# Schedule of the attention phase and its hand-over to the expert phase: the two early expert steps removed, and the first block's exponentials and probability transposes issued sooner

A Trainium2 kernel in raw Bass, reviewed for correctness before it was run.

## The reference

~~~python
import numpy as np
import jax
import jax.numpy as jnp
def _softmax(x, axis=-1):
    return jax.nn.softmax(x, axis=axis)
def _gelu(x):
    return jax.nn.gelu(x, approximate=True)
def _silu(x):
    return jax.nn.silu(x)
def _sigmoid(x):
    return jax.nn.sigmoid(x)
def _layernorm(x, axis=-1, eps=1e-05):
    m = jnp.mean(x, axis=axis, keepdims=True)
    v = jnp.var(x, axis=axis, keepdims=True)
    return (x - m) / jnp.sqrt(v + eps)
def _scatter_add(tgt, idx, src, axis=0):
    return tgt.at[idx].add(src)
def _segment_sum(src, seg, n):
    return jax.ops.segment_sum(src, seg, n)
kernel_name = 'mk_metaformer_d1_conv_nchw256_r4_a75ec5'
def setup_inputs(seed: int=0):
    np.random.seed(seed)
    _w = jnp.asarray
    def _rec_inputs():
        import jax
        import jax.numpy as jnp
        _gk = jax.random.key(seed)
        x = 7.22e-05 + 1 * jax.random.normal(jax.random.fold_in(_gk, 1), (8, 64, 16, 16), jnp.float32)
        return x
    x = _rec_inputs()
    def _L0_conv_setup():
        import jax, jax.numpy as jnp
        import numpy as np
        key = jax.random.key(seed)
        ks = jax.random.split(key, 7)
        B, C, H, W = (8, 64, 16, 16)
        Ck, Cv, Co = (32, 32, 64)
        s = lambda fan_in: 1.0 / np.sqrt(fan_in)
        return {'x': jax.random.normal(ks[0], (B, C, H, W), dtype=jnp.float32), 'w_kq': jax.random.normal(ks[1], (Ck, C), dtype=jnp.float32) * s(C), 'b_kq': jax.random.normal(ks[2], (Ck,), dtype=jnp.float32) * s(C), 'w_v': jax.random.normal(ks[3], (Cv, C), dtype=jnp.float32) * s(C), 'b_v': jax.random.normal(ks[4], (Cv,), dtype=jnp.float32) * s(C), 'w_o': jax.random.normal(ks[5], (Co, Cv), dtype=jnp.float32) * s(Cv), 'b_o': jax.random.normal(ks[6], (Co,), dtype=jnp.float32) * s(Cv)}
    _L0_conv_all = _L0_conv_setup()
    _L0_conv_in = {k: v for k, v in _L0_conv_all.items() if k in ('w_kq', 'b_kq', 'w_v', 'b_v', 'w_o', 'b_o')}
    del _L0_conv_all
    def _L0_ffn_setup():
        import jax, jax.numpy as jnp
        import numpy as np
        N_EXPERTS = 8
        TOP_K = 2
        key = jax.random.key(seed)
        ks = jax.random.split(key, 5)
        B, T, C, E, H = (8, 512, 64, 8, 682)
        scale = 1.0 / np.sqrt(C)
        return {'x': jax.random.normal(ks[0], (B, T, C), dtype=jnp.float32), 'router_w': jax.random.normal(ks[1], (E, C), dtype=jnp.float32) * scale, 'w1': jax.random.normal(ks[2], (E, H, C), dtype=jnp.float32) * scale, 'w2': jax.random.normal(ks[3], (E, C, H), dtype=jnp.float32) * (1.0 / np.sqrt(H)), 'w3': jax.random.normal(ks[4], (E, H, C), dtype=jnp.float32) * scale}
    _L0_ffn_all = _L0_ffn_setup()
    _L0_ffn_in = {k: v for k, v in _L0_ffn_all.items() if k in ('router_w', 'w1', 'w2', 'w3')}
    del _L0_ffn_all
    return {'x': x, 'L0_conv_w_kq': _L0_conv_in['w_kq'], 'L0_conv_b_kq': _L0_conv_in['b_kq'], 'L0_conv_w_v': _L0_conv_in['w_v'], 'L0_conv_b_v': _L0_conv_in['b_v'], 'L0_conv_w_o': _L0_conv_in['w_o'], 'L0_conv_b_o': _L0_conv_in['b_o'], 'L0_ffn_router_w': _L0_ffn_in['router_w'], 'L0_ffn_w1': _L0_ffn_in['w1'], 'L0_ffn_w2': _L0_ffn_in['w2'], 'L0_ffn_w3': _L0_ffn_in['w3']}
def reference(x, L0_conv_w_kq, L0_conv_b_kq, L0_conv_w_v, L0_conv_b_v, L0_conv_w_o, L0_conv_b_o, L0_ffn_router_w, L0_ffn_w1, L0_ffn_w2, L0_ffn_w3):
    import jax
    import jax.numpy as jnp
    def _L0_conv_ref(x, w_kq, b_kq, w_v, b_v, w_o, b_o):
        import jax, jax.numpy as jnp
        import numpy as np
        B, C, H, W = x.shape
        N = H * W
        xf = x.reshape(B, C, N)
        kq = jnp.einsum('kc,bcn->bkn', w_kq, xf) + b_kq[None, :, None]
        v = jnp.einsum('vc,bcn->bvn', w_v, xf) + b_v[None, :, None]
        sim = jnp.einsum('bkn,bkm->bnm', kq, kq)
        attn = jax.nn.softmax(sim, axis=-1)
        ctx = jnp.einsum('bnm,bvm->bvn', attn, v)
        out = jnp.einsum('ov,bvn->bon', w_o, ctx) + b_o[None, :, None]
        return out.reshape(B, -1, H, W)
    def _L0_ffn_ref(x, router_w, w1, w2, w3):
        import jax, jax.numpy as jnp
        import numpy as np
        N_EXPERTS = 8
        TOP_K = 2
        B, T, C = x.shape
        flat = x.reshape(-1, C)
        logits = flat @ router_w.T
        probs = jax.nn.softmax(logits, axis=-1)
        topk_probs, topk_idx = jax.lax.top_k(probs, TOP_K)
        topk_probs = topk_probs / (jnp.sum(topk_probs, axis=-1, keepdims=True) + 1e-09)
        onehot = jax.nn.one_hot(topk_idx, N_EXPERTS, dtype=flat.dtype)
        gates = jnp.einsum('nk,nke->ne', topk_probs, onehot)
        h1 = jnp.einsum('nc,ehc->neh', flat, w1)
        h3 = jnp.einsum('nc,ehc->neh', flat, w3)
        h = jax.nn.silu(h1) * h3
        y = jnp.einsum('neh,ech->nec', h, w2)
        out = jnp.einsum('ne,nec->nc', gates, y)
        return out.reshape(B, T, C)
    def _gn(v, G=32, eps=1e-05):
        B_, C_, H_, W_ = v.shape
        g = v.reshape(B_, G, C_ // G, H_, W_)
        m = jnp.mean(g, axis=(2, 3, 4), keepdims=True)
        s = jnp.var(g, axis=(2, 3, 4), keepdims=True)
        return ((g - m) / jnp.sqrt(s + eps)).reshape(v.shape)
    def _ln_c(v, eps=1e-06):
        m = jnp.mean(v, axis=1, keepdims=True)
        s = jnp.var(v, axis=1, keepdims=True)
        return (v - m) / jnp.sqrt(s + eps)
    def _ln_t(v, eps=1e-05):
        m = jnp.mean(v, axis=-1, keepdims=True)
        s = jnp.var(v, axis=-1, keepdims=True)
        return (v - m) / jnp.sqrt(s + eps)
    def _to_tokens(v):
        B_, C_, H_, W_ = v.shape
        return v.reshape(B_, C_, H_ * W_).transpose(0, 2, 1)
    def _from_tokens(t, like):
        B_, C_, H_, W_ = like.shape
        return t.transpose(0, 2, 1).reshape(B_, C_, H_, W_)
    x = x + _L0_conv_ref(_ln_c(x), L0_conv_w_kq, L0_conv_b_kq, L0_conv_w_v, L0_conv_b_v, L0_conv_w_o, L0_conv_b_o)
    t = _to_tokens(x)
    t = t + _L0_ffn_ref(_ln_t(t), L0_ffn_router_w, L0_ffn_w1, L0_ffn_w2, L0_ffn_w3)
    x = _from_tokens(t, x)
    return x
_drawn_inputs = setup_inputs
def setup_inputs(seed=0):
    import zlib
    import numpy as np
    out = dict(_drawn_inputs(seed))
    spreads = {}
    factors = {'L0_conv_b_kq': 4.796}
    for name, (base, spread) in spreads.items():
        noise = np.random.default_rng([zlib.crc32(name.encode()), seed]).standard_normal(out[name].shape)
        drawn = base * np.exp(spread * noise) if base else spread * noise
        out[name] = jnp.asarray(drawn.astype(out[name].dtype))
    for name, factor in factors.items():
        out[name] = (out[name] * factor).astype(out[name].dtype)
    return out
~~~

## The kernel before

This version passed the check below.

Parts that the change does not touch are left out, as marked.

~~~python
from contextlib import ExitStack
import concourse.bass as bass
from concourse import mybir
F32 = mybir.dt.float32
F32R = mybir.dt.float32r
ALU = mybir.AluOpType
ACT = mybir.ActivationFunctionType
AX = mybir.AxisListType
B, C, N = 8, 64, 256
CK = 32
E, H = 8, 682
P = 128
TILES = B * N // P
BLK = 512
NBLK = B * N // BLK
TPB = BLK // P
BPB = BLK // N
PAIRS = E // 2
CHUNKS = -(-2 * H // P)
SEAM = H // P
SLOTS = SEAM + 1
PW = CHUNKS * P
STEPS = PAIRS * CHUNKS
EARLY = 2
LAG = 4
RING = 4
EPS = (1e-6, 1e-5)
ROT = 16
DVE_LO = (6, 11, 16, 22, 27, 33, 38, 43)
def metaformer(nc, x_tok, projections, value_output, b_o, w1_t, w3_t, w2_t, gates_dram, out):
    with ExitStack() as ctx:
        def sb(name, shape, dt=F32):
            return ctx.enter_context(nc.sbuf_tensor(name, shape, dt))
        def sem(name):
            return ctx.enter_context(nc.semaphore(name))
        bank = [ctx.enter_context(nc.psum_tensor(f"bank{i}", [P, BLK], F32)) for i in range(8)]
        ident = sb("ident", [P, P])
        order_val = sb("order_val", [P, E])
        neg_half = sb("neg_half", [P, TILES])
        ones_row = sb("ones_row", [1, P])
        w1_raw = sb("w1_raw", [P, 2, PW])
        w3_raw = sb("w3_raw", [P, 2, PW])
        w2_raw = sb("w2_raw", [P, 2, 2 * SLOTS, C])
        w1_split = sb("w1_split", [P, PAIRS, PW], F32R)
        w3_split = sb("w3_split", [P, PAIRS, PW], F32R)
# ... lines 46 to 76 left out
        gatesT = sb("gatesT", [P, P])
        act_sb = sb("act_sb", [P, 2, BLK])
        hid = sb("hid", [P, RING, BLK])
        hid_hi = sb("hid_hi", [P, RING, BLK], F32R)
        hid_lo = sb("hid_lo", [P, RING, BLK], F32R)
        gate_b = sb("gate_b", [P, 2, BLK])
        gated = sb("gated", [P, BLK])
# ... lines 84 to 86 left out
        x_lo = t_lo[:].rearrange("p (k n) -> p k n", n=BLK)
        probs = act_sb[:].rearrange("p r (i n) -> p r i n", n=N)
        kq_left, kq_right = hid_hi[:, 2:4, :], hid_lo[:, 2:4, :]
        xn = hid[:].rearrange("p r (t h c) -> p (r t) h c", h=2, c=C)
        wv, wo = vo[:, 0:2 * C], vo[:, 2 * C:3 * C]
        bk, bv = proj[:, CK + E:], vo[:, 3 * C:]
# ... lines 93 to 113 left out
        probsT_done = sem("probsT_done")
        probsT_copied = [sem("probsT_copied_dve"), sem("probsT_copied_act")]
        attn_done = sem("attn_done")
        sum_inverted = sem("sum_inverted")
# ... lines 118 to 126 left out
        w_hi_made, w_lo_made = sem("w_hi_made"), sem("w_lo_made")
        h1_done, h3_done = sem("h1_done"), sem("h3_done")
        silu_done = sem("silu_done")
        hid_done = sem("hid_done")
        hid_hi_made = sem("hid_hi_made")
        hid_lo_pool, hid_lo_dve = sem("hid_lo_pool"), sem("hid_lo_dve")
        hid_used = sem("hid_used")
# ... lines 134 to 140 left out
        S_BANK, PT_BANK, O_BANK, U_BANK = bank[0:2], bank[2:4], bank[4], bank[5]
        T_BANK, K_BANK = bank[6], bank[7]
        H1_BANK, H3_BANK, Y_BANK = bank[0:2], bank[2:4], bank[4:6]
        CONST_DMAS = 3
        RAW_DMAS = 5
        def tiles(k):
            return slice(TPB * k, TPB * (k + 1))
        def cols(k):
            return slice(BLK * k, BLK * (k + 1))
        def step_no(base, place):
            return base * STEPS + place
        def lo_wait(eng, base, place):
            blk, s = divmod(place, STEPS)
            n_dve = sum(d < s for d in DVE_LO)
# ... lines 155 to 159 left out
        FIRST = [CHUNKS * (e // 2) + SEAM * (e % 2) for e in range(E)]
        LAST = [f + SEAM for f in FIRST]
        ROUTE_AT = 4
        TURN_AT = ROUTE_AT + 5
        TRANSPOSE_T_AT = 15
        GATE_AT = {(l + LAG + 1 + (e == 1)) % STEPS: (e, (l + LAG + 1) // STEPS) for e, l in enumerate(LAST) if e}
        GATE_AT[13] = (0, 0)
        FOLD_AT, RESULT_AT = 11, 12
        TAIL = RESULT_AT + 1
# ... lines 169 to 178 left out
        def _(sp):
# ... lines 180 to 205 left out
            with sp.Fori(0, NBLK - 1) as blk:
                for e in range(E):
                    sp.wait_ge(y_gated, (blk + 1) * E + e - 1)
                    load_gate(blk + 1, e)
                    if e == 1:
                        sp.wait_ge(result_ready, blk + 1)
                        sp.dma_start(out[:, bass.ds(blk * BPB, BPB), :],
                                     tT[:, bass.ds(blk * BLK, BLK)].rearrange("c (b n) -> c b n", n=N)
                                     ).then_inc(stored, 16)
            sp.wait_ge(result_ready, NBLK)
            sp.dma_start(out[:, BPB * (NBLK - 1):, :],
                         tT[:, cols(NBLK - 1)].rearrange("c (b n) -> c b n", n=N)).then_inc(stored, 16)
            sp.wait_ge(stored, 16 * NBLK)
        @block.gpsimd
        def _(pool):
# ... lines 221 to 223 left out
            nc.gpsimd.affine_select(out=ident[:], in_=ident[:], compare_op=ALU.not_equal, fill=1.0, base=0,
                                    pattern=[[-1, P]], channel_multiplier=1).then_inc(consts_made, 1)
            nc.gpsimd.iota(order_val[:], pattern=[[-1, E]], base=E, channel_multiplier=0, allow_small_or_imprecise_dtypes=True
                          ).then_inc(consts_made, 1)
            def inverse_deviation(norm, k):
# ... lines 229 to 262 left out
            for q in range(1, PAIRS):
# ... lines 264 to 270 left out
                split_low_rest(q, NBLK + q + (q + 1 == PAIRS))
            def tick(base, place, first, tail):
                s = place % STEPS
                if s in DVE_LO or tail:
                    return
                n = step_no(base, place)
                pool.wait_ge(hid_hi_made, n + 1)
                if not (first and place < RING):
                    pool.wait_ge(hid_used, n - RING + 1)
                nc.gpsimd.tensor_tensor(hid_lo[:, s % RING, :], hid[:, s % RING, :],
                                        hid_hi[:, s % RING, :].bitcast(F32), ALU.subtract).then_inc(hid_lo_pool, 1)
            run_blocks(pool, tick)
        @block.scalar
        def _(act):
            def x_high(k):
                act.wait_ge(xT_done, k + 1)
                nc.scalar.copy(x_hi[:, k, :], T_BANK[:]).then_inc(x_hi_ready, 1)
            def kq_high(k):
                act.wait_ge(kq_done, k + 1)
                if k >= 2:
                    act.wait_ge(sim_done, BPB * (k - 1))
                nc.scalar.activation(kq_left[:, k % 2, :], K_BANK[:], ACT.Identity, bias=bk).then_inc(kq_hi_ready, 1)
            def kq_stack(k):
                act.wait_ge(kq_hi_ready, k + 1)
                for rows in (slice(0, CK), slice(2 * CK, 3 * CK)):
                    nc.scalar.copy(kq_right[rows, k % 2, :], kq_left[0:CK, k % 2, :]).then_inc(kq_stacked[0], 1)
            def u_copy(k):
                act.wait_ge(u_done, k + 1)
                nc.scalar.copy(u_sb[:, tiles(k), 0:C],
                               U_BANK[:, 0:TPB * C].rearrange("p (t c) -> p t c", c=C)).then_inc(u_copied, 1)
            def exponentials(b):
                act.wait_ge(max_ready, b + 1)
                if b >= 2:
                    act.wait_ge(probsT_done, b - 1)
                for i in range(2):
                    nc.scalar.activation(probs[:, b % 2, i, :], S_BANK[b % 2][:, N * i:N * (i + 1)], ACT.Exp,
                                         bias=neg_max[:, b, i:i + 1]).then_inc(probs_ready, 1)
            def probsT_copy(b):
                act.wait_ge(probsT_done, b + 1)
                if b >= 2:
                    act.wait_ge(attn_done, b - 1)
                nc.scalar.copy(probsT[:, b % 2, :, :], PT_BANK[b % 2][:]).then_inc(probsT_copied[1], 1)
            def t_high(k):
                act.wait_ge(tnT_done, k + 1)
                nc.scalar.copy(t_hi[:, cols(k)], T_BANK[:]).then_inc(hi_ready, 1)
            def split_high_w1(q):
                act.wait_ge(raw_loaded[q % 2], 16 * RAW_DMAS * (q // 2 + 1))
                nc.scalar.copy(w1_split[:, q, :], w1_raw[:, q % 2, :]).then_inc(w_hi_made, 1)
            def split_high_rest(q):
                nc.scalar.copy(w3_split[:, q, :], w3_raw[:, q % 2, :]).then_inc(w_hi_made, 1)
                nc.scalar.copy(w2_split[:, 2 * SLOTS * q:2 * SLOTS * (q + 1), 0, :],
                               w2_raw[:, q % 2, :, :]).then_inc(w_hi_made, 1)
            def silu(base, place, first):
                s, n = place % STEPS, step_no(base, place)
                act.wait_ge(h1_done, n + 1)
                if not (first and place < 2):
                    act.wait_ge(hid_done, n - 1)
                nc.scalar.activation(act_sb[:, s % 2, :], H1_BANK[s % 2][:], ACT.Silu).then_inc(silu_done, 1)
            x_high(0)
            act.wait_ge(consts_loaded, 16 * CONST_DMAS)
            kq_high(0)
            u_copy(0)
            kq_stack(0)
            split_high_w1(0)
            x_high(1)
            exponentials(0)
            exponentials(1)
            kq_high(1)
            u_copy(1)
            kq_stack(1)
            split_high_rest(0)
            for k in range(NBLK):
                probsT_copy(BPB * k + 1)
                if k + 1 == NBLK:
                    split_high_rest(k)
                else:
                    exponentials(BPB * (k + 1))
                    exponentials(BPB * (k + 1) + 1)
                if k + 2 < NBLK:
                    x_high(k + 2)
                if k + 2 < NBLK:
                    split_high_w1(k + 1)
                    kq_high(k + 2)
                    u_copy(k + 2)
                    kq_stack(k + 2)
                if k + 1 == NBLK:
                    for place in range(EARLY):
                        silu(0, place, first=True)
                if k >= 1:
                    t_high(k - 1)
                if k + 2 < NBLK:
                    split_high_rest(k + 1)
                elif k + 2 == NBLK:
                    split_high_w1(k + 1)
            def tick(base, place, first, tail):
                s = place % STEPS
                n = step_no(base, place)
                if not tail and not (first and place < EARLY):
                    silu(base, place, first)
                if place >= 1 and place <= STEPS or not tail and not (first and place == 0):
                    r = (s - 1) % RING
                    act.wait_ge(hid_done, n)
                    if not (first and place < RING + 1):
                        act.wait_ge(hid_used, n - RING)
                    nc.scalar.copy(hid_hi[:, r, :], hid[:, r, :]).then_inc(hid_hi_made, 1)
                if first and place == ROUTE_AT - 2:
                    t_high(NBLK - 1)
                if first and place == ROUTE_AT:
                    act.wait_ge(shifted, 1)
                    nc.scalar.activation(expo[:], picked[:], ACT.Exp).then_inc(exponents, 1)
                if s == TRANSPOSE_T_AT + 1 and not tail:
                    act.wait_ge(tT_done, base + place // STEPS + 1)
                    nc.scalar.copy(tT[:, bass.ds((base + place // STEPS) * BLK, BLK)],
                                   bank[7][0:C, :]).then_inc(tT_copied, 1)
                if s == FOLD_AT and not first and not (tail and place < STEPS):
                    act.wait_ge(acc_added, (base + place // STEPS) * (E - 1))
                    nc.scalar.copy(half[:], acc[C:P, :]).then_inc(half_moved, 1)
            run_blocks(act, tick)
        @block.vector
        def _(dve):
# ... lines 391 to 402 left out
            def normalise(norm, k, src, dst, done):
                dve.wait_ge(rstd_ready, NBLK * norm + k + 1)
                for t in range(TPB):
                    tile = TPB * k + t
                    ins = nc.vector.tensor_scalar(dst[:, t, :, :], src[:, tile:tile + 1, :].to_broadcast([P, 2, C]),
                                                  moments[:, norm, tile, 0:1], rstd[:, norm, tile:tile + 1],
                                                  ALU.subtract, ALU.mult)
                ins.then_inc(done, 1)
            def normalise_x(k):
                normalise(0, k, x_sb, xn[:, tiles(k), :, :], xn_ready)
            def t_statistics(k):
                dve.wait_ge(t_ready, TPB * (k + 1))
                statistics(1, k, t_sb)
            def normalise_t(k):
                if k >= 2:
                    dve.wait_ge(tnT_done, k - 1)
                normalise(1, k, t_sb, tn[:, k % 2, :, :, :], tn_ready)
            def x_low(k):
                dve.wait_ge(x_hi_ready, k + 1)
                nc.vector.tensor_tensor(x_lo[:, k, :], T_BANK[:], x_hi[:, k, :].bitcast(F32),
                                        ALU.subtract).then_inc(x_lo_ready, 1)
            def kq_low(k):
                dve.wait_ge(kq_hi_ready, k + 1)
                if k >= 2:
                    dve.wait_ge(sim_done, BPB * (k - 1))
                low = kq_left[2 * CK:P, k % 2, :]
                nc.vector.scalar_tensor_tensor(out=low, in0=K_BANK[2 * CK:P, :], scalar=bk[2 * CK:P],
# ... lines 430 to 432 left out
                for rows in (slice(CK, 2 * CK), slice(3 * CK, P)):
                    nc.vector.tensor_copy(kq_right[rows, k % 2, :], kq_left[2 * CK:3 * CK, k % 2, :]
                                          ).then_inc(kq_stacked[1], 1)
            def row_max(b):
                dve.wait_ge(sim_done, b + 1)
                nc.vector.tensor_reduce(neg_max[:, b, :], S_BANK[b % 2][:].rearrange("p (i n) -> p i n", n=N),
                                        AX.X, ALU.max, negate=True).then_inc(max_ready, 1)
            def probsT_copy(b):
                dve.wait_ge(probsT_done, b + 1)
                if b >= 2:
                    dve.wait_ge(attn_done, b - 1)
                nc.vector.tensor_copy(probsT[:, b % 2, :, :], PT_BANK[b % 2][:].rearrange("p (j n) -> p j n", n=N)
                                      ).then_inc(probsT_copied[0], 1)
            def residual(b):
                at = (b % BPB) * 2 * (C + 1)
                o = O_BANK[:, at:at + 2 * (C + 1)].rearrange("p (i c) -> p i c", c=C + 1)
                dve.wait_ge(attn_done, BPB * (b // BPB + 1))
                if b == 0:
                    dve.wait_ge(bias_added, 1)
                nc.vector.reciprocal(inv_sum[:, b, :], o[:, :, C]).then_inc(sum_inverted, 1)
                dve.wait_ge(sum_inverted, b + 1)
                for i in range(2):
                    nc.vector.scalar_tensor_tensor(out=t_sb[:, 2 * b + i, :], in0=o[:, i, 0:C],
                                                   scalar=inv_sum[:, b, i:i + 1], in1=x_bias[:, 2 * b + i, :],
                                                   op0=ALU.mult, op1=ALU.add).then_inc(t_ready, 1)
            def t_low(k):
                dve.wait_ge(hi_ready, k + 1)
                nc.vector.tensor_tensor(t_lo[:, cols(k)], T_BANK[:], t_hi[:, cols(k)].bitcast(F32),
                                        ALU.subtract).then_inc(lo_ready, 1)
            def logits_copy(k):
                dve.wait_ge(logits_done, k + 1)
                nc.vector.tensor_copy(logits[:, tiles(k), :],
# ... lines 465 to 469 left out
            def largest(scores, value, mask):
                chain(nc.vector.tensor_tensor(mask, scores, per_e(value), ALU.is_equal))
                chain(nc.vector.tensor_tensor(mask, mask, order_val[:].unsqueeze(1).to_broadcast([P, TILES, E]),
                                              ALU.mult))
                chain(nc.vector.tensor_reduce(code, mask, AX.X, ALU.max))
                chain(nc.vector.tensor_tensor(mask, mask, per_e(code), ALU.is_equal))
            def route(part):
                if part == 0:
                    largest(logits[:], top, is_top[:, 0])
                if part == 1:
                    chain(nc.vector.scalar_tensor_tensor(out=rest[:], in0=is_top[:, 0], scalar=-3e38, in1=logits[:],
                                                         op0=ALU.mult, op1=ALU.add))
                    chain(nc.vector.tensor_reduce(second, rest[:], AX.X, ALU.max))
                if part == 2:
                    largest(rest[:], second, is_top[:, 1])
                if part == 3:
                    chain(nc.vector.tensor_tensor(is_top[:, 0], is_top[:, 0], is_top[:, 1], ALU.add))
                    dve.wait_ge(exponents, 1)
                    chain(nc.vector.tensor_tensor(picked[:], is_top[:, 0], expo[:], ALU.mult))
                if part == 4:
                    nc.vector.tensor_reduce(chosen, picked[:], AX.X, ALU.add).then_inc(dve_step, 1)
                    steps[0] += 1
                    chain(nc.vector.tensor_reduce(total, expo[:], AX.X, ALU.add))
                    chain(nc.vector.scalar_tensor_tensor(out=share, in0=total, scalar=1e-9, in1=chosen,
                                                         op0=ALU.mult, op1=ALU.add))
                    chain(nc.vector.reciprocal(share, share))
                if part == 5:
                    nc.vector.tensor_tensor(gates[:].rearrange("p (t e) -> p t e", e=E), picked[:], per_e(share),
                                            ALU.mult).then_inc(gates_ready, 1)
            nc.vector.memset(ones_row[:], 1.0).then_inc(dve_consts, 1)
            nc.vector.memset(u_sb[:, :, C:C + 1], 1.0).then_inc(dve_consts, 1)
# ... lines 501 to 503 left out
            for whole, split in ((proj[:, 0:CK].unsqueeze(1).to_broadcast([P, P // CK, CK]), wk),
                                 (proj[:, CK:CK + E], router)):
                chain(nc.vector.tensor_copy(split[:], whole))
                nc.vector.tensor_tensor(split[C:P], whole[C:P], split[C:P].bitcast(F32),
                                        ALU.subtract).then_inc(dve_consts, 1)
            normalise_x(0)
            dve.wait_ge(wu_done, 1)
            chain(nc.vector.tensor_copy(wu[:], bank[0][:, 0:C]))
            nc.vector.tensor_tensor(wu[C:P, :], bank[0][C:P, 0:C], wu[C:P, :].bitcast(F32),
                                    ALU.subtract).then_inc(dve_consts, 1)
            dve.wait_ge(bias_done, 1)
            nc.vector.tensor_copy(bias[:], bank[1][:, 0:C]).then_inc(bias_copied, 1)
            x_low(0)
            dve.wait_ge(x_loaded[1], 16)
            statistics(0, 1, x_sb)
            kq_low(0)
            normalise_x(1)
            row_max(0)
            row_max(1)
            x_low(1)
            statistics(0, 2, x_sb)
            statistics(0, 3, x_sb)
            normalise_x(2)
            kq_low(1)
            def hidden(base, place, first):
                s, n = place % STEPS, step_no(base, place)
                dve.wait_ge(silu_done, n + 1)
                dve.wait_ge(h3_done, n + 1)
                if not (first and place < RING):
                    dve.wait_ge(hid_hi_made, n - RING + 1)
                    lo_wait(dve, base, place - RING)
                nc.vector.tensor_tensor(hid[:, s % RING, :], H3_BANK[s % 2][:], act_sb[:, s % 2, :],
                                        ALU.mult).then_inc(hid_done, 1)
            def last_block(place):
                if place == 0:
                    normalise_t(NBLK - 1)
                if place == ROUTE_AT - 2:
                    logits_copy(NBLK - 2)
                if place == ROUTE_AT - 2:
                    t_low(NBLK - 1)
                if place == ROUTE_AT - 1:
                    logits_copy(NBLK - 1)
                    dve.wait_ge(logits_copied, NBLK)
                    chain(nc.vector.tensor_reduce(top, logits[:], AX.X, ALU.max))
                    nc.vector.tensor_tensor(picked[:], logits[:], per_e(top), ALU.subtract).then_inc(shifted, 1)
                for part in {ROUTE_AT: (0, 1), ROUTE_AT + 1: (2,), ROUTE_AT + 2: (3, 4), ROUTE_AT + 3: (5,)}.get(place, ()):
                    route(part)
            for k in range(NBLK):
                probsT_copy(BPB * k)
                if k + 1 < NBLK:
                    row_max(BPB * (k + 1))
                    row_max(BPB * (k + 1) + 1)
                if k >= 2:
                    logits_copy(k - 2)
                if k >= 1:
                    normalise_t(k - 1)
                if k + 2 < NBLK:
                    x_low(k + 2)
                if k + 1 == NBLK:
                    for place in range(EARLY):
                        hidden(0, place, first=True)
                residual(BPB * k)
                residual(BPB * k + 1)
                t_statistics(k)
                if k + 2 < NBLK:
                    kq_low(k + 2)
                if k + 3 < NBLK:
                    normalise_x(k + 3)
                if k >= 1:
                    t_low(k - 1)
            def tick(base, place, first, tail):
                blk, s = divmod(place, STEPS)
                n = step_no(base, place)
                if not tail and not (first and place < EARLY):
                    hidden(base, place, first)
                if first:
                    last_block(place)
                if first and place == TURN_AT + 1:
                    dve.wait_ge(gates_turned, 1)
                    nc.vector.tensor_copy(gatesT[:], bank[6][:, 0:P]).then_inc(gatesT_ready, 1)
                if s == TRANSPOSE_T_AT - 2 and not tail:
                    if not first:
                        dve.wait_ge(tT_done, base + blk)
                    nc.vector.tensor_copy(t_stage[:], t_sb[:, bass.ds((base + blk) * TPB, TPB), :].unsqueeze(2)
                                          .to_broadcast([P, TPB, 2, C])).then_inc(t_staged, 1)
                s2 = (s - 2) % STEPS
                if s2 in DVE_LO and not (first and place < 2) and place - 2 < (STEPS if tail else 2 * STEPS):
                    dve.wait_ge(hid_hi_made, n - 1)
                    if not (first and place - 2 < RING):
                        dve.wait_ge(hid_used, n - 2 - RING + 1)
                    nc.vector.tensor_tensor(hid_lo[:, s2 % RING, :], hid[:, s2 % RING, :],
                                            hid_hi[:, s2 % RING, :].bitcast(F32), ALU.subtract
                                            ).then_inc(hid_lo_dve, 1)
                if s in GATE_AT:
                    e, late = GATE_AT[s]
                    of = blk - late
                    if of >= 0 and not (tail and of > 0):
                        ee = base * E + of * E + e
                        dve.wait_ge(hid_used, step_no(base, of * STEPS + LAST[e]) + 1)
                        dve.wait_ge(gate_loaded[e % 2], 16 * ((base + of) * (E // 2) + e // 2 + 1))
                        if e == 0:
                            if not first:
                                dve.wait_ge(result_ready, base + of)
                            nc.vector.tensor_tensor(acc[:], Y_BANK[e % 2][:], gate_b[:, e % 2, :],
                                                    ALU.mult).then_inc(y_gated, 1)
                        else:
                            if e > 1:
                                dve.wait_ge(acc_added, (base + of) * (E - 1) + e - 1)
                            nc.vector.tensor_tensor(gated[:], Y_BANK[e % 2][:], gate_b[:, e % 2, :],
                                                    ALU.mult).then_inc(y_gated, 1)
                            dve.wait_ge(y_gated, ee + 1)
                            nc.vector.tensor_tensor(acc[:], acc[:], gated[:], ALU.add).then_inc(acc_added, 1)
                if s in (FOLD_AT, RESULT_AT) and not first and not (tail and blk == 0):
                    res = tT[:, bass.ds((base + blk - 1) * BLK, BLK)]
                    if s == FOLD_AT:
# ... lines 619 to 627 left out
        def _(pe):
            def transpose_x(k):
# ... lines 630 to 634 left out
                ins.then_inc(xT_done, 1)
            def key_query(k):
                pe.wait_ge(x_hi_ready, k + 1)
                if k >= 1:
                    pe.wait_ge(kq_lo_ready, k)
                nc.tensor.matmul(K_BANK[:], wk[:], x_hi[:, k, :], start=True, stop=False)
                pe.wait_ge(x_lo_ready, k + 1)
                nc.tensor.matmul(K_BANK[:], wk[:], x_lo[:, k, :], start=False, stop=True).then_inc(kq_done, 1)
            def value_out(k):
                if k >= 1:
                    pe.wait_ge(u_copied, k)
                for t in range(TPB):
                    for part, ends in ((x_hi, (True, False)), (x_lo, (False, True))):
                        ins = nc.tensor.matmul(U_BANK[:, C * t:C * (t + 1)], part[:, k, P * t:P * (t + 1)],
                                               wu[:], start=ends[0], stop=ends[1])
                ins.then_inc(u_done, 1)
            def similarity(b):
                k, i0 = b // BPB, N * (b % BPB)
                pe.wait_ge(kq_stacked[0], 2 * (k + 1))
                pe.wait_ge(kq_stacked[1], 2 * (k + 1))
                if b >= 2:
                    pe.wait_ge(probs_ready, 2 * (b - 1))
                for i in range(2):
                    ins = nc.tensor.matmul(S_BANK[b % 2][:, N * i:N * (i + 1)],
                                           kq_left[:, k % 2, i0 + P * i:i0 + P * (i + 1)],
                                           kq_right[:, k % 2, i0:i0 + N], start=True, stop=True)
                ins.then_inc(sim_done, 1)
            def transpose_probs(b):
                pe.wait_ge(probs_ready, 2 * (b + 1))
                if b >= 2:
                    pe.wait_ge(probsT_copied[b % 2], b // 2)
                for i in range(2):
                    for j in range(2):
                        ins = nc.tensor.transpose(PT_BANK[b % 2][:, N * j + P * i:N * j + P * (i + 1)],
                                                  probs[:, b % 2, i, P * j:P * (j + 1)], ident[:])
                ins.then_inc(probsT_done, 1)
            def attend(b):
                at = (b % BPB) * 2 * (C + 1)
                pe.wait_ge(probsT_copied[b % 2], b // 2 + 1)
                pe.wait_ge(u_copied, b // BPB + 1)
                if b >= 2:
                    pe.wait_ge(t_ready, TPB * (b // BPB))
                for i in range(2):
                    for j in range(2):
# ... lines 679 to 682 left out
            def transpose_t(k):
# ... lines 684 to 689 left out
                ins.then_inc(tnT_done, 1)
            def route(k):
                pe.wait_ge(lo_ready, k + 1)
                pe.wait_ge(kq_lo_ready, NBLK)
                if k >= 1:
                    pe.wait_ge(logits_copied, k)
                for t in range(TPB):
                    own = slice(BLK * k + P * t, BLK * k + P * (t + 1))
                    for part, ends in ((t_hi, (True, False)), (t_lo, (False, True))):
                        ins = nc.tensor.matmul(K_BANK[:, E * t:E * (t + 1)], part[:, own], router[:],
                                               start=ends[0], stop=ends[1])
                ins.then_inc(logits_done, 1)
            pe.wait_ge(consts_loaded, 16 * CONST_DMAS)
            pe.wait_ge(consts_made, 3)
            pe.wait_ge(dve_consts, 2)
            nc.tensor.matmul(bank[0][:, 0:C], wv, wo, start=True, stop=True).then_inc(wu_done, 1)
            nc.tensor.matmul(bank[1][:, 0:C], bv.to_broadcast([CK, P]), wo, start=True, stop=False)
            nc.tensor.matmul(bank[1][:, 0:C], ones_row[:], bo[:], start=False, stop=True).then_inc(bias_done, 1)
            transpose_x(0)
            pe.wait_ge(dve_consts, 5)
            key_query(0)
            value_out(0)
            pe.wait_ge(bias_copied, 1)
            similarity(0)
            similarity(1)
            transpose_x(1)
            key_query(1)
            value_out(1)
            def up(base, place, first):
                blk, s = divmod(place, STEPS)
                n = step_no(base, place)
                q, j = divmod(s, CHUNKS)
                if place < STEPS and j == 0 and (first or base is NBLK - 1 or True):
                    pe.wait_ge(w_hi_made, 3 * (q + 1))
                    pe.wait_ge(w_lo_made, 3 * (q + 1))
                own = bass.ds((base + blk) * BLK, BLK)
                for split, banks, freed, done in ((w1_split, H1_BANK, silu_done, h1_done),
                                                  (w3_split, H3_BANK, hid_done, h3_done)):
                    w = split[:, q, P * j:P * (j + 1)]
                    if not (first and place < 2):
                        pe.wait_ge(freed, n - 1)
                    nc.tensor.matmul(banks[s % 2][:], w, t_hi[:, own], start=True, stop=False)
                    nc.tensor.matmul(banks[s % 2][:], w, t_lo[:, own], start=False, stop=True).then_inc(done, 1)
            for k in range(NBLK):
                transpose_probs(BPB * k)
                transpose_probs(BPB * k + 1)
                if k + 1 < NBLK:
                    similarity(BPB * (k + 1))
                    similarity(BPB * (k + 1) + 1)
                if k >= 2:
                    route(k - 2)
                if k + 2 < NBLK:
                    transpose_x(k + 2)
                if k + 1 == NBLK:
                    pe.wait_ge(probsT_copied[0], NBLK)
                    up(0, 0, first=True)
                attend(BPB * k)
                if k + 1 == NBLK and EARLY > 1:
                    pe.wait_ge(probsT_copied[1], NBLK)
                    up(0, 1, first=True)
                attend(BPB * k + 1)
                if k + 2 < NBLK:
                    key_query(k + 2)
                    value_out(k + 2)
                if k >= 1:
                    transpose_t(k - 1)
            def down(base, place, first):
                blk, s = divmod(place, STEPS)
                q, j = divmod(s, CHUNKS)
                pe.wait_ge(hid_hi_made, step_no(base, place) + 1)
                lo_wait(pe, base, place)
                slots = ([(0, j)] if j <= SEAM else []) + ([(1, j - SEAM)] if j >= SEAM else [])
                for side, slot in slots:
                    if slot == 0 and not (first and q == 0):
                        pe.wait_ge(y_gated, (base + blk) * E + 2 * q + side - 1)
                    w = w2_split[:, 2 * SLOTS * q + SLOTS * side + slot, :, :]
                    nc.tensor.matmul(Y_BANK[side][:], w, hid_hi[:, s % RING, :], start=(slot == 0), stop=False)
                    ins = nc.tensor.matmul(Y_BANK[side][:], w, hid_lo[:, s % RING, :], start=False,
                                           stop=(slot == SEAM))
                ins.then_inc(hid_used, 1)
            def tick(base, place, first, tail):
                blk, s = divmod(place, STEPS)
                if not tail and not (first and place < EARLY):
                    up(base, place, first)
                if first and place == ROUTE_AT - 3:
                    route(NBLK - 2)
                if first and place == ROUTE_AT - 2:
                    transpose_t(NBLK - 1)
                if first and place == ROUTE_AT - 1:
                    route(NBLK - 1)
                if first and place == TURN_AT:
                    pe.wait_ge(gates_ready, 1)
                    nc.tensor.transpose(bank[6][:, 0:P], gates[:], ident[:]).then_inc(gates_turned, 1)
                if s == TRANSPOSE_T_AT and not tail:
                    pe.wait_ge(t_staged, base + blk + 1)
                    if not first:
                        pe.wait_ge(tT_copied, base + blk)
                    for t in range(TPB):
                        ins = nc.tensor.transpose(bank[7][:, P * t:P * (t + 1)], t_stage[:, t, :, :], ident[:])
                    ins.then_inc(tT_done, 1)
                if place >= LAG and (not tail or place - LAG < STEPS):
                    down(base, place - LAG, first)
            run_blocks(pe, tick)
def kernel(**inputs):
# ... lines 794 to 805 left out
    arrays = {
        "x_tok": a["x"].reshape(B, C, N // P, P).transpose(3, 0, 2, 1).reshape(P, TILES, C),
        "projections": np.concatenate([np.tile(a["L0_conv_w_kq"].T, (2, 1)), np.tile(a["L0_ffn_router_w"].T, (2, 1)),
                                       np.tile(a["L0_conv_b_kq"], P // CK)[:, None]], axis=1),
# ... lines 810 to 818 left out
    args = [nc.dram_tensor(k, v.shape, F32, kind="ExternalInput").ap() for k, v in arrays.items()]
    out = nc.dram_tensor("out", (B, C, N), F32, kind="ExternalOutput").ap()
    gates_dram = nc.dram_tensor("gates_dram", (TILES * E, P), F32).ap()
# ... lines 822 to 825 left out
~~~

## The change

The version folds the two expert-FFN steps that were issued inside the last attention block back into the ordinary step loop, so each engine's `tick` handles every step from place 0 and `EARLY` disappears. In the prologue it moves work on the first two batches' attention forward. ScalarE takes both exponentials before it copies `x_high(1)`, and TensorE transposes those probabilities before `key_query(1)` and `value_out(1)`. The arithmetic is meant to stay the same; the issue order on ScalarE, VectorE and TensorE moves, and two TensorE waits are dropped.

~~~diff
--- before.py
+++ after.py
@@ -20,9 +20,8 @@
 SEAM = H // P
 SLOTS = SEAM + 1
 PW = CHUNKS * P
 STEPS = PAIRS * CHUNKS
-EARLY = 2
 LAG = 4
 RING = 4
 EPS = (1e-6, 1e-5)
 ROT = 16
@@ -319,23 +318,17 @@
             def split_high_rest(q):
                 nc.scalar.copy(w3_split[:, q, :], w3_raw[:, q % 2, :]).then_inc(w_hi_made, 1)
                 nc.scalar.copy(w2_split[:, 2 * SLOTS * q:2 * SLOTS * (q + 1), 0, :],
                                w2_raw[:, q % 2, :, :]).then_inc(w_hi_made, 1)
-            def silu(base, place, first):
-                s, n = place % STEPS, step_no(base, place)
-                act.wait_ge(h1_done, n + 1)
-                if not (first and place < 2):
-                    act.wait_ge(hid_done, n - 1)
-                nc.scalar.activation(act_sb[:, s % 2, :], H1_BANK[s % 2][:], ACT.Silu).then_inc(silu_done, 1)
             x_high(0)
             act.wait_ge(consts_loaded, 16 * CONST_DMAS)
             kq_high(0)
             u_copy(0)
             kq_stack(0)
             split_high_w1(0)
-            x_high(1)
             exponentials(0)
             exponentials(1)
+            x_high(1)
             kq_high(1)
             u_copy(1)
             kq_stack(1)
             split_high_rest(0)
@@ -352,11 +345,8 @@
                     split_high_w1(k + 1)
                     kq_high(k + 2)
                     u_copy(k + 2)
                     kq_stack(k + 2)
-                if k + 1 == NBLK:
-                    for place in range(EARLY):
-                        silu(0, place, first=True)
                 if k >= 1:
                     t_high(k - 1)
                 if k + 2 < NBLK:
                     split_high_rest(k + 1)
@@ -364,10 +354,13 @@
                     split_high_w1(k + 1)
             def tick(base, place, first, tail):
                 s = place % STEPS
                 n = step_no(base, place)
-                if not tail and not (first and place < EARLY):
-                    silu(base, place, first)
+                if not tail:
+                    act.wait_ge(h1_done, n + 1)
+                    if not (first and place < 2):
+                        act.wait_ge(hid_done, n - 1)
+                    nc.scalar.activation(act_sb[:, s % 2, :], H1_BANK[s % 2][:], ACT.Silu).then_inc(silu_done, 1)
                 if place >= 1 and place <= STEPS or not tail and not (first and place == 0):
                     r = (s - 1) % RING
                     act.wait_ge(hid_done, n)
                     if not (first and place < RING + 1):
@@ -524,17 +517,28 @@
             statistics(0, 2, x_sb)
             statistics(0, 3, x_sb)
             normalise_x(2)
             kq_low(1)
-            def hidden(base, place, first):
-                s, n = place % STEPS, step_no(base, place)
-                dve.wait_ge(silu_done, n + 1)
-                dve.wait_ge(h3_done, n + 1)
-                if not (first and place < RING):
-                    dve.wait_ge(hid_hi_made, n - RING + 1)
-                    lo_wait(dve, base, place - RING)
-                nc.vector.tensor_tensor(hid[:, s % RING, :], H3_BANK[s % 2][:], act_sb[:, s % 2, :],
-                                        ALU.mult).then_inc(hid_done, 1)
+            for k in range(NBLK):
+                probsT_copy(BPB * k)
+                if k + 1 < NBLK:
+                    row_max(BPB * (k + 1))
+                    row_max(BPB * (k + 1) + 1)
+                if k >= 2:
+                    logits_copy(k - 2)
+                if k >= 1:
+                    normalise_t(k - 1)
+                if k + 2 < NBLK:
+                    x_low(k + 2)
+                residual(BPB * k)
+                residual(BPB * k + 1)
+                t_statistics(k)
+                if k + 2 < NBLK:
+                    kq_low(k + 2)
+                if k + 3 < NBLK:
+                    normalise_x(k + 3)
+                if k >= 1:
+                    t_low(k - 1)
             def last_block(place):
                 if place == 0:
                     normalise_t(NBLK - 1)
                 if place == ROUTE_AT - 2:
@@ -547,36 +551,19 @@
                     chain(nc.vector.tensor_reduce(top, logits[:], AX.X, ALU.max))
                     nc.vector.tensor_tensor(picked[:], logits[:], per_e(top), ALU.subtract).then_inc(shifted, 1)
                 for part in {ROUTE_AT: (0, 1), ROUTE_AT + 1: (2,), ROUTE_AT + 2: (3, 4), ROUTE_AT + 3: (5,)}.get(place, ()):
                     route(part)
-            for k in range(NBLK):
-                probsT_copy(BPB * k)
-                if k + 1 < NBLK:
-                    row_max(BPB * (k + 1))
-                    row_max(BPB * (k + 1) + 1)
-                if k >= 2:
-                    logits_copy(k - 2)
-                if k >= 1:
-                    normalise_t(k - 1)
-                if k + 2 < NBLK:
-                    x_low(k + 2)
-                if k + 1 == NBLK:
-                    for place in range(EARLY):
-                        hidden(0, place, first=True)
-                residual(BPB * k)
-                residual(BPB * k + 1)
-                t_statistics(k)
-                if k + 2 < NBLK:
-                    kq_low(k + 2)
-                if k + 3 < NBLK:
-                    normalise_x(k + 3)
-                if k >= 1:
-                    t_low(k - 1)
             def tick(base, place, first, tail):
                 blk, s = divmod(place, STEPS)
                 n = step_no(base, place)
-                if not tail and not (first and place < EARLY):
-                    hidden(base, place, first)
+                if not tail:
+                    dve.wait_ge(silu_done, n + 1)
+                    dve.wait_ge(h3_done, n + 1)
+                    if not (first and place < RING):
+                        dve.wait_ge(hid_hi_made, n - RING + 1)
+                        lo_wait(dve, base, place - RING)
+                    nc.vector.tensor_tensor(hid[:, s % RING, :], H3_BANK[s % 2][:], act_sb[:, s % 2, :],
+                                            ALU.mult).then_inc(hid_done, 1)
                 if first:
                     last_block(place)
                 if first and place == TURN_AT + 1:
                     dve.wait_ge(gates_turned, 1)
@@ -712,10 +699,30 @@
             pe.wait_ge(bias_copied, 1)
             similarity(0)
             similarity(1)
             transpose_x(1)
+            transpose_probs(0)
+            transpose_probs(1)
             key_query(1)
             value_out(1)
+            for k in range(NBLK):
+                if k >= 1:
+                    transpose_probs(BPB * k)
+                    transpose_probs(BPB * k + 1)
+                if k + 1 < NBLK:
+                    similarity(BPB * (k + 1))
+                    similarity(BPB * (k + 1) + 1)
+                if k >= 2:
+                    route(k - 2)
+                if k + 2 < NBLK:
+                    transpose_x(k + 2)
+                attend(BPB * k)
+                attend(BPB * k + 1)
+                if k + 2 < NBLK:
+                    key_query(k + 2)
+                    value_out(k + 2)
+                if k >= 1:
+                    transpose_t(k - 1)
             def up(base, place, first):
                 blk, s = divmod(place, STEPS)
                 n = step_no(base, place)
                 q, j = divmod(s, CHUNKS)
@@ -729,31 +736,8 @@
                     if not (first and place < 2):
                         pe.wait_ge(freed, n - 1)
                     nc.tensor.matmul(banks[s % 2][:], w, t_hi[:, own], start=True, stop=False)
                     nc.tensor.matmul(banks[s % 2][:], w, t_lo[:, own], start=False, stop=True).then_inc(done, 1)
-            for k in range(NBLK):
-                transpose_probs(BPB * k)
-                transpose_probs(BPB * k + 1)
-                if k + 1 < NBLK:
-                    similarity(BPB * (k + 1))
-                    similarity(BPB * (k + 1) + 1)
-                if k >= 2:
-                    route(k - 2)
-                if k + 2 < NBLK:
-                    transpose_x(k + 2)
-                if k + 1 == NBLK:
-                    pe.wait_ge(probsT_copied[0], NBLK)
-                    up(0, 0, first=True)
-                attend(BPB * k)
-                if k + 1 == NBLK and EARLY > 1:
-                    pe.wait_ge(probsT_copied[1], NBLK)
-                    up(0, 1, first=True)
-                attend(BPB * k + 1)
-                if k + 2 < NBLK:
-                    key_query(k + 2)
-                    value_out(k + 2)
-                if k >= 1:
-                    transpose_t(k - 1)
             def down(base, place, first):
                 blk, s = divmod(place, STEPS)
                 q, j = divmod(s, CHUNKS)
                 pe.wait_ge(hid_hi_made, step_no(base, place) + 1)
@@ -768,9 +752,9 @@
                                            stop=(slot == SEAM))
                 ins.then_inc(hid_used, 1)
             def tick(base, place, first, tail):
                 blk, s = divmod(place, STEPS)
-                if not tail and not (first and place < EARLY):
+                if not tail:
                     up(base, place, first)
                 if first and place == ROUTE_AT - 3:
                     route(NBLK - 2)
                 if first and place == ROUTE_AT - 2:
~~~

## The check

The check is the build for the chip, then a run in the instruction-level simulator with its race detector on. The run must end, and the outputs must be finite and agree with the reference within bounds. The ways it can end:

A. it passes
B. a data race: two accesses to the same memory (SBUF, PSUM or DRAM) that nothing orders, a PSUM bank conflict among them
C. a semaphore race: a wait that different increments can meet, or an increment or clear that is not ordered with a wait and can change what the wait sees
D. deadlock or hang: instructions wait on each other for ever, whether the build finds the cycle, the simulator stops, or the run times out
E. NaN or inf turns up in an output or on the way
F. wrong values: finite, but they differ from the reference by more than the check allows
G. a read of memory that was never written or still holds another tile's data, or an access out of bounds
H. the build refuses the kernel: no space, an operand or instruction that the hardware rules do not allow, or a check of the builder such as low-precision accumulation
I. the chip stops the program with an error

## The review, before the run

The arithmetic, operands, tile shapes and dtypes of every instruction are unchanged. The risk is therefore in ordering: a wait cycle in the prologue, or a reuse that only the old order protected.

**Prologue wait cycle.** This is the place that deserves the least trust.
- ScalarE now blocks on `max_ready` 1 and 2 before `x_high(1)`.
- VectorE issues `row_max(0)` and `row_max(1)` after `normalise_x(1)` and before `x_low(1)`. They need only `sim_done` 1 and 2.
- TensorE issues both similarities before `transpose_x(1)`. They need `kq_stacked` at 2 on each semaphore, from `kq_stack(0)` and `kq_low(0)`, which both precede.
- So the exponentials finish without `x_high(1)`.
- TensorE then runs `transpose_x(1)` and `transpose_probs(0)`, `(1)`, which need `probs_ready` 2 and 4. ScalarE has already made both increments possible.
- `key_query(1)` needs `x_hi_ready` 2, `kq_lo_ready` 1 and `x_lo_ready` 2. `x_high(1)` and `x_low(1)` supply the first and last, and neither depends on `key_query(1)`.
- `value_out(1)` needs `u_copied` 1, which is earlier still.
- `normalise_x(1)` needs the second `rstd_ready`, but the old `x_high(1)` already depended on it through `transpose_x(1)`. No new GpSimd dependency closes a loop.

**Early transposes.** `PT_BANK` is banks 2 and 3, which nothing uses before these transposes. They fall between complete matmul groups, so no accumulation is open. The loop skips them with `if k >= 1`, so `probsT_done` still counts 8. `exponentials(2)` still waits for `probsT_done` 1 before overwriting `probs[:, 0]`. `probsT_done` no longer implies `kq_done` 2, but `kq_high(1)` and `u_copy(1)` wait on their own semaphores. `kq_low(2)` waits on `sim_done` 2.

**Lost waits before `up`.** The old `pe.wait_ge(probsT_copied[0], NBLK)` and its partner protected banks 2 and 3 against the `H3_BANK` writes. `up(0, 0)` now comes after `attend(6)` and `attend(7)`, whose `pe.wait_ge(probsT_copied[b % 2], b // 2 + 1)` asks for 4 on each semaphore. That is the same value. Banks 0 and 1 (`S_BANK`, then `H1_BANK`) are free once `transpose_probs(7)` has seen `probs_ready` 16. Each exponential follows its `row_max`.

**Aliases.**
- `act_sb` holds `probs`. The first SiLU waits for `h1_done` 1, issued after the last transpose of `probs`.
- `hid` holds `xn`. Its first write follows `h3_done`, after every `transpose_x`.
- Slots 2 and 3 of `hid_hi` and `hid_lo` hold `kq_left` and `kq_right`. They are rewritten only from place 3 on, after all similarities.

**Banks 4 and 5.** `down` first writes them at place 4. `transpose_t(3)` at place 2 needs the last normalised tokens, which follow both final residual reads of `O_BANK`. The `U_BANK` reads are covered by `u_copied` 4 in `attend`.

**Counts.**
- Places 0 and 1 now issue SiLU, product and up-projection exactly once each, in `tick`, so `h1_done`, `h3_done`, `silu_done` and `hid_done` keep their numbering.
- At place 2, `up` waits for `silu_done` 1 and `hid_done` 1. VectorE makes the latter at place 0, before `normalise_t(3)`.
- ScalarE's `hid_hi` copy at place 1 needs `hid_done` 1.
- `w_hi_made` keeps its order and total of 12.

**Last attention block.** `normalise_t(2)` leads to `transpose_t(2)`, `t_high(2)` and `t_low(2)` with no expert step in between, a shorter chain than before. `t_hi` and `t_lo` of block 0 are covered by `route(0)`, which waits for `lo_ready` 1.

**Names and numerics.** Every visible use of `EARLY`, `hidden` and `silu` as helpers is gone, and `up` is defined before its remaining caller. A use of `EARLY` in an omitted line is the small build risk. Float results should be identical to the earlier version's, routing included. No buffer gains a reader ahead of its writer.

Chances: A 94%, B 2%, C 0.5%, D 2%, E 0.2%, F 0.4%, G 0.3%, H 0.5%, I 0.1%.

Forecast: A

## The result

The version passed the check.

## Which parts matter

Each of these was run through the same check:

- the change without its part at lines 323 to 338 (from `def silu(base, place, first):`) of the kernel before: passed the check

## Why

The change alters issue order and drops two TensorE waits, so the question is whether every wait can still be met and every reuse is still ordered. The full version passed. So did the version that keeps `x_high(1)` ahead of the two exponentials on ScalarE. Either order of those calls on ScalarE therefore works with the other two engines as they stand, and the argument below rests on the orders of those two.

**No cycle in the prologue.**
- TensorE issues `similarity(0)`, `similarity(1)`, `transpose_x(1)`, and only then `transpose_probs(0)` and `(1)`, which wait with `pe.wait_ge(probs_ready, 2 * (b + 1))`.
- ScalarE's exponentials wait for `max_ready`. VectorE raises it in `row_max(0)` and `row_max(1)`, which come before `x_low(1)` in its stream and need only `sim_done`.
- Nothing printed on this path waits for `x_high(1)`, and the run confirms that the new ScalarE order ends.
- With the old ScalarE order, `x_high(1)` needs `xT_done` 2, and TensorE's `transpose_x(1)` precedes the probability transposes. That order ends too.

Three slips would have hung it (none run):
- Transposes placed before `similarity(0)` on TensorE: they wait for exponentials, which wait for a row maximum, which waits for a similarity later in the same TensorE stream.
- `x_low(1)` placed before `row_max(0)` on VectorE, with the new ScalarE order: `x_low(1)` waits for `x_high(1)`, which sits behind exponentials that wait for the later `row_max`.
- Transposes placed before `transpose_x(1)`, with the old ScalarE order: `x_high(1)` waits for `transpose_x(1)`, which sits behind transposes that wait for exponentials issued after `x_high(1)`.

**Counts.** The guard `if k >= 1:` keeps one transpose group per batch, 8 increments of `probsT_done`. Without it, batches 0 and 1 would be transposed twice. The second transposes could write banks 2 and 3 during the copies out. The two extra increments would also satisfy later `probsT_done` waits early, such as `probsT_copy(2)`'s wait for 3. Not run.

**Banks 2 and 3 passing to `H3_BANK`.** The removed lines `pe.wait_ge(probsT_copied[0], NBLK)` and `pe.wait_ge(probsT_copied[1], NBLK)` were needed while `up` ran ahead of the last attends. Now `up(0, 0)` follows `attend(6)` and `attend(7)`. Their `pe.wait_ge(probsT_copied[b % 2], b // 2 + 1)` comes to 4 for both batches, and `NBLK` is 4. Leaving an `up` call in its old place without its wait would have let a matmul write a bank that a copy was still reading. Not run.

**Banks 0 and 1 passing to `H1_BANK`.** `transpose_probs(7)` waits for `probs_ready` 16, so all exponentials have read the scores. Each exponential waits on `max_ready`, so the row maxima have read them as well.

**Shared SBUF.**
- `probs` is a view of `act_sb`. The first SiLU waits for `h1_done` 1, which TensorE raises after its last transpose of `probs`.
- `xn` is a view of `hid`. The first product waits for `h3_done` 1, after every `transpose_x`.

**Expert steps.** `tick` now does places 0 and 1 once on each engine, so `n + 1` still names step `n`. At place 2, `up` waits for `silu_done` 1 and `hid_done` 1, both raised at place 0.

The runs do not separate the expert-step move from the early transposes. No run left out only one of them, and no timing is shown. The waits in the omitted lines, for instance inside `transpose_x`, cannot be read here.

## On a chip

The PSUM page says that two engines on one bank and quadrant at once raise a collision error on the chip. The hand-over of banks 0 to 5 from attention to the expert steps therefore rests there on the same semaphores that the simulator saw. No chip run and no timing is shown, so whether the new order is faster or slower is open.

## The review in hindsight

The forecast of A was right. Two steps decided it. One followed the prologue across three engines and found that "the exponentials finish without `x_high(1)`". The other worked out that the attends' wait "asks for 4 on each semaphore", the same value as the waits taken out.

The review ranked the prologue as the place of least trust. The left-out run bears this out only partly, since the ScalarE order there works either way. The old ScalarE order needs TensorE to keep `transpose_x(1)` ahead of `transpose_probs(0)`. The new one, which the review had to judge, needs VectorE to keep `row_max(0)` and `row_max(1)` ahead of `x_low(1)`, and the review named that order.

One alias in the printed lines goes unmentioned: `x_lo` is a view of `t_lo`. It is safe and readable from the code. `t_low(k)` waits for `hi_ready`, `t_high(k)` waits for `tnT_done`, and TensorE issues `value_out(k)` before `transpose_t(k)`.

## What to carry to other kernels

When work is moved earlier on one in-order engine, write the streams of all engines it trades semaphores with side by side, and check that no wait depends on an instruction behind it in its own stream. When a wait is deleted, find the wait, still ahead of the reuse, that now covers the same bank and compare the two values with real numbers, as 4 against `NBLK` here. When a call moves out of a loop, check that a guard keeps the number of increments the same.
